# Rescheduling the per-image pipeline of a split-fp16 linear-attention kernel: order of key splits, bias adds, first query split, projection-product banks and semaphores, and the turn-back/finish steps

A Trainium2 kernel in raw Bass, reviewed for correctness before it was run.

## The reference

~~~python
import numpy as np
import jax
import jax.numpy as jnp
def _softmax(x, axis=-1):
    return jax.nn.softmax(x, axis=axis)
def _gelu(x):
    return jax.nn.gelu(x, approximate=True)
def _silu(x):
    return jax.nn.silu(x)
def _sigmoid(x):
    return jax.nn.sigmoid(x)
def _layernorm(x, axis=-1, eps=1e-5):
    m = jnp.mean(x, axis=axis, keepdims=True)
    v = jnp.var(x, axis=axis, keepdims=True)
    return (x - m) / jnp.sqrt(v + eps)
def _scatter_add(tgt, idx, src, axis=0):
    return tgt.at[idx].add(src)
def _segment_sum(src, seg, n):
    return jax.ops.segment_sum(src, seg, n)
kernel_name = 'mk_conv_preact_d1_conv_nchw256_8faacb'
def setup_inputs(seed: int = 0):
    np.random.seed(seed)
    _w = jnp.asarray
    def _rec_inputs():
        import jax
        import jax.numpy as jnp
        _gk = jax.random.key(seed)
        x = -0.0003929 + 0.9999 * jax.random.normal(jax.random.fold_in(_gk, 1), (16, 256, 64, 64), jnp.float32)
        return x
    x = _rec_inputs()
    def _L0_conv_setup():
        import jax, jax.numpy as jnp
        import numpy as np
        EPS = 1e-05
        BN_EPS = 1e-05
        key = jax.random.key(seed)
        ks = jax.random.split(key, 7)
        B, C, H, W = (16, 256, 64, 64)
        return {'x': jax.random.normal(ks[0], (B, C, H, W), dtype=jnp.float32), 'w_qkv': jax.random.normal(ks[1], (3 * C, C), dtype=jnp.float32) * C ** (-0.5), 'w_proj': jax.random.normal(ks[2], (C, C), dtype=jnp.float32) * C ** (-0.5), 'bn_gamma': jax.random.uniform(ks[3], (C,), dtype=jnp.float32, minval=0.5, maxval=1.5), 'bn_beta': jax.random.normal(ks[4], (C,), dtype=jnp.float32) * 0.1, 'bn_mean': jax.random.normal(ks[5], (C,), dtype=jnp.float32) * 0.1, 'bn_var': jax.random.uniform(ks[6], (C,), dtype=jnp.float32, minval=0.5, maxval=1.5)}
    _L0_conv_all = _L0_conv_setup()
    _L0_conv_in = {k: v for k, v in _L0_conv_all.items() if k in ('w_qkv', 'w_proj', 'bn_gamma', 'bn_beta', 'bn_mean', 'bn_var', )}
    del _L0_conv_all
    return {
        "x": x,
        "L0_conv_w_qkv": _L0_conv_in["w_qkv"],
        "L0_conv_w_proj": _L0_conv_in["w_proj"],
        "L0_conv_bn_gamma": _L0_conv_in["bn_gamma"],
        "L0_conv_bn_beta": _L0_conv_in["bn_beta"],
        "L0_conv_bn_mean": _L0_conv_in["bn_mean"],
        "L0_conv_bn_var": _L0_conv_in["bn_var"],
    }
def reference(x, L0_conv_w_qkv, L0_conv_w_proj, L0_conv_bn_gamma, L0_conv_bn_beta, L0_conv_bn_mean, L0_conv_bn_var):
    import jax
    import jax.numpy as jnp
    def _L0_conv_ref(x, w_qkv, w_proj, bn_gamma, bn_beta, bn_mean, bn_var):
        import jax, jax.numpy as jnp
        import numpy as np
        EPS = 1e-05
        BN_EPS = 1e-05
        B, C, H, W = x.shape
        N = H * W
        xf = x.reshape(B, C, N)
        qkv = jnp.einsum('oc,bcn->bon', w_qkv, xf)
        qkv = qkv.reshape(B, C, 3, N).transpose(0, 3, 1, 2)
        q = jax.nn.relu(qkv[..., 0])
        k = jax.nn.relu(qkv[..., 1])
        v = qkv[..., 2]
        v = jnp.concatenate([v, jnp.ones((B, N, 1), dtype=v.dtype)], axis=-1)
        kv = jnp.einsum('bnc,bnv->bcv', k, v)
        out = jnp.einsum('bnc,bcv->bnv', q, kv)
        out = out[..., :-1] / (out[..., -1:] + EPS)
        out = out.transpose(0, 2, 1)
        y = jnp.einsum('oc,bcn->bon', w_proj, out)
        scale = bn_gamma / jnp.sqrt(bn_var + BN_EPS)
        y = (y - bn_mean[:, None]) * scale[:, None] + bn_beta[:, None]
        return y.reshape(B, C, H, W)
    def _gn(v, G=32, eps=1e-5):
        B_, C_, H_, W_ = v.shape
        g = v.reshape(B_, G, C_ // G, H_, W_)
        m = jnp.mean(g, axis=(2, 3, 4), keepdims=True)
        s = jnp.var(g, axis=(2, 3, 4), keepdims=True)
        return ((g - m) / jnp.sqrt(s + eps)).reshape(v.shape)
    def _ln_c(v, eps=1e-6):
        m = jnp.mean(v, axis=1, keepdims=True)
        s = jnp.var(v, axis=1, keepdims=True)
        return (v - m) / jnp.sqrt(s + eps)
    def _ln_t(v, eps=1e-5):
        m = jnp.mean(v, axis=-1, keepdims=True)
        s = jnp.var(v, axis=-1, keepdims=True)
        return (v - m) / jnp.sqrt(s + eps)
    def _to_tokens(v):
        B_, C_, H_, W_ = v.shape
        return v.reshape(B_, C_, H_ * W_).transpose(0, 2, 1)
    def _from_tokens(t, like):
        B_, C_, H_, W_ = like.shape
        return t.transpose(0, 2, 1).reshape(B_, C_, H_, W_)
    x = x + _L0_conv_ref(_gn(x), L0_conv_w_qkv, L0_conv_w_proj, L0_conv_bn_gamma, L0_conv_bn_beta, L0_conv_bn_mean, L0_conv_bn_var)
    return x
_drawn_inputs = setup_inputs
def setup_inputs(seed=0):
    import zlib
    import numpy as np
    out = dict(_drawn_inputs(seed))
    spreads = {}
    factors = {'L0_conv_w_qkv': 3.001, 'L0_conv_w_proj': 3.057, 'L0_conv_bn_var': 3.514}
    for name, (base, spread) in spreads.items():
        noise = np.random.default_rng([zlib.crc32(name.encode()), seed]).standard_normal(out[name].shape)
        drawn = base * np.exp(spread * noise) if base else spread * noise
        out[name] = jnp.asarray(drawn.astype(out[name].dtype))
    for name, factor in factors.items():
        out[name] = (out[name] * factor).astype(out[name].dtype)
    return out
~~~

## The kernel before

This version passed the check below.

~~~python
import concourse.bass as bass
import numpy as np
from concourse import mybir
from contextlib import ExitStack
F32 = mybir.dt.float32
F16 = mybir.dt.float16
ALU = mybir.AluOpType
ACT = mybir.ActivationFunctionType
AX = mybir.AxisListType.X
P = 128
GROUPS = 32
GN_EPS = 1e-5
BN_EPS = 1e-5
ATT_EPS = 1e-5
TINY = 1e-30
def attention_program(nc, x, w_qkv, w_proj, gamma, beta, bn_mean, bn_var, out):
    B, C, HH, WW = x.shape
    N = HH * WW
    H = C // P
    PER = C // GROUPS
    CH = 512
    NCH = N // CH
    PAIR = 2 * P
    NP = N // PAIR
    KAPPA = 1.0 / (4 * N)
    C1 = C + 1
    CB = CH // P
    P1 = P + 1
    TP = P + 16
    xd = x.rearrange("b (h p) y z -> b p h (y z)", p=P)
    od = out.rearrange("b (h p) y z -> b p h (y z)", p=P)
    wqkv_d = w_qkv.rearrange("(h p j) i -> p h (j i)", p=P, j=3)
    wproj_d = w_proj.rearrange("(h p) i -> p h i", p=P)
    ctx = ExitStack()
    with ctx:
        def sb(name, shape, dt=F32):
            return ctx.enter_context(nc.sbuf_tensor(name, shape, dt))
        def sem(name):
            return ctx.enter_context(nc.semaphore(name))
        xs = sb("xs", [P, 2, H, N])
        xsp = sb("xsp", [P, 2, NCH, 2, H, CH], F16)
        xn = sb("xn", [P, 2, H, CH])
        khi = sb("khi", [P, 2, 2, C], F16)
        klo = sb("klo", [P, 2, 2, C], F16)
        xt = sb("xt", [P, NCH, 2, H, CB, TP], F16)
        work = sb("work", [P, 16 * C])
        yt = work[:, 0:8 * C].rearrange("p (s g n c) -> p s g n c", s=2, g=2, n=2)
        q_split = work[:, 8 * C:16 * C].bitcast(F16).rearrange("p (l s h c) -> p l s h c", l=2, s=2, h=H)
        qhi, qlo = q_split[:, 0], q_split[:, 1]
        w3 = work[:, 0:6 * C].rearrange("p (h c) -> p h c", h=H)
        wn = work[:, 6 * C:10 * C].rearrange("p (j h c) -> p j h c", j=2, h=H)
        wp = work[:, 10 * C:12 * C].rearrange("p (h c) -> p h c", h=H)
        wpt = work[:, 12 * C:14 * C].rearrange("p (h c) -> p h c", h=H)
        pv = work[:, 14 * C:16 * C].rearrange("p (h c) -> p h c", h=H)
        rden = sb("rden", [P, 2, 2])
        den = sb("den", [P, 2, 2])
        kx = sb("kx", [P, H, H, P1])
        kxt = sb("kxt", [P, H, C])
        mt = sb("mt", [P, H, 2, C + 2], F16)
        wqh = sb("wqh", [P, H, C], F16)
        wql = sb("wql", [P, H, C], F16)
        wkh = sb("wkh", [P, H, C], F16)
        wkl = sb("wkl", [P, H, C], F16)
        pvt = sb("pvt", [P, H, C])
        ident = sb("ident", [P, P])
        bn = sb("bn", [P, 4, H])
        rmax = sb("rmax", [P, 2, H])
        rinv = sb("rinv", [P, 2, H])
        pmax = sb("pmax", [P, H])
        pinv = sb("pinv", [P, H])
        rr = sb("rr", [P, H])
        rrm = sb("rrm", [P, 1])
        rall = sb("rall", [P, 1])
        rallc = sb("rallc", [P, 1])
        rallinv = sb("rallinv", [P, 1])
        rho = sb("rho", [P, H])
        deps = sb("deps", [P, 1])
        bs = sb("bs", [P, 8, H])
        oscale = sb("oscale", [P, H])
        obias = sb("obias", [P, H])
        bst = sb("bst", [P, H, NCH, 6])
        cst = sb("cst", [P, 32])
        cstT = sb("cstT", [P, 32])
        gsum = sb("gsum", [P, 32 // PER])
        gexp = sb("gexp", [P, 2, 32])
        gdev = sb("gdev", [P, 32])
        gsq = sb("gsq", [P, 32])
        gsum2 = sb("gsum2", [P, 32 // PER])
        gback = sb("gback", [P, 2, 32])
        gvar = sb("gvar", [P, H])
        gstd = sb("gstd", [P, H])
        nr = sb("nr", [P, 4, H])
        gmean = sb("gmean", [P, H])
        grstd = sb("grstd", [P, H])
        ps = ctx.enter_context(nc.psum_tensor("ps", [P, 8, 512], F32))
        def ps_k(slot):
            return ps[:, 4 + 2 * slot, :].rearrange("p (n c) -> p n c", n=2)
        def ps_sum(h):
            return ps[:, h, 0:H * P1].rearrange("p (g c) -> p g c", g=H)
        ps_kxt = ps[:, 4, :].rearrange("p (g c) -> p g c", g=H)
        ps_m = ps[:, 6, :].rearrange("p (h c) -> p h c", h=H)
        s_w3 = sem("s_w3")
        s_wp = sem("s_wp")
        s_w = sem("s_w")
        s_id = sem("s_id")
        s_wabs = sem("s_wabs")
        s_wt = sem("s_wt")
        s_wthi = sem("s_wthi")
        s_wtlo = sem("s_wtlo")
        s_pv = sem("s_pv")
        s_pvn = sem("s_pvn")
        s_rrm = sem("s_rrm")
        s_rall = sem("s_rall")
        s_bnv = sem("s_bnv")
        s_bnsqrt = sem("s_bnsqrt")
        s_consts = sem("s_consts")
        s_set = sem("s_set")
        s_first = [sem(f"s_first{j}") for j in range(NCH)]
        s_load = sem("s_load")
        s_store = sem("s_store")
        s_bst = sem("s_bst")
        s_stat = sem("s_stat")
        s_gvar = sem("s_gvar")
        s_gstd = sem("s_gstd")
        s_xn = sem("s_xn")
        s_xhi = sem("s_xhi")
        s_xlo = sem("s_xlo")
        s_stood = sem("s_stood")
        s_stood_v = sem("s_stood_v")
        s_xt = sem("s_xt")
        s_kx = sem("s_kx")
        s_khi = sem("s_khi")
        s_klo = sem("s_klo")
        s_sum = sem("s_sum")
        s_kx0 = sem("s_kx0")
        s_kx1 = sem("s_kx1")
        s_kxT = sem("s_kxT")
        s_kxt = sem("s_kxt")
        s_m = sem("s_m")
        s_mhi = sem("s_mhi")
        s_mlo = sem("s_mlo")
        s_mk = sem("s_mk")
        s_q = sem("s_q")
        s_qhi = sem("s_qhi")
        s_qlo = sem("s_qlo")
        s_y = sem("s_y")
        s_dsum = sem("s_dsum")
        s_rden = sem("s_rden")
        s_yt = sem("s_yt")
        s_fin = sem("s_fin")
        s_out = sem("s_out")
        s_xb = sem("s_xb")
        SMALL_LOADS = 4
        FIRST_SPLITS = ((3,), (4,), (5,), (6, 7))
        block = ctx.enter_context(nc.Block())
        @block.sync
        def _(sp):
            def load(b, slot, c0, landed=s_load):
                sp.dma_start(xs[:, slot, :, bass.ds(c0, CH)],
                             xd[b, :, :, bass.ds(c0, CH)]).then_inc(landed, 16)
            def transpose(b, j, slot):
                sp.wait_ge(s_xlo, NCH * b + j + 1)
                sp.sem_inc(s_stood, 1)
                if not isinstance(b, int) or b:
                    sp.wait_ge(s_sum, NP * b)
                    sp.sem_inc(s_stood, 1)
                if not isinstance(b, int) or b or j:
                    sp.wait_ge(s_xt, 16 * (NCH * b + j))
                    sp.sem_inc(s_stood, 1)
                sp.dma_start_transpose(xt[:, j].rearrange("p s h n c -> p (s h n) c")[:, :, 0:P],
                                       xsp[:, slot, j].rearrange("p s h c -> p (s h c)")
                                       ).then_inc(s_xt, 16)
            def store(b, j, slot):
                sp.wait_ge(s_out, 2 + H * (b * NCH + j + 1))
                sp.dma_start(od[b, :, :, bass.ds(j * CH, CH)],
                             xs[:, slot, :, bass.ds(j * CH, CH)]).then_inc(s_store, 16)
            sp.dma_start(w3[:, :, :], wqkv_d).then_inc(s_w3, 16)
            for j in range(NCH):
                load(0, 0, j * CH, s_first[j])
            for j in range(NCH):
                transpose(0, j, 0)
                if j:
                    sp.wait_ge(s_load, 16 * j)
                load(1, 1, j * CH)
            with sp.Fori(0, B - 2) as b:
                slot = b & 1
                with sp.Fori(0, NCH) as j:
                    transpose(b + 1, j, 1 - slot)
                    store(b, j, slot)
                    sp.wait_ge(s_load, 16 * (NCH * (b + 1) + j))
                    sp.sem_inc(s_stood, 1)
                    sp.wait_ge(s_store, 16 * (b * NCH + j + 1))
                    load(b + 2, slot, j * CH)
            with sp.Fori(0, NCH) as j:
                transpose(B - 1, j, (B - 1) & 1)
                store(B - 2, j, (B - 2) & 1)
            with sp.Fori(0, NCH) as j:
                store(B - 1, j, (B - 1) & 1)
            sp.wait_ge(s_store, 16 * NCH * B)
        @block.gpsimd
        def _(pool):
            nc.gpsimd.memset(ident[:, :], 0.0).then_inc(s_id, 1)
            pool.wait_ge(s_id, 1)
            nc.gpsimd.affine_select(out=ident[:, :], in_=ident[:, :], compare_op=ALU.not_equal, fill=1.0,
                                    base=0, pattern=[[-1, P]], channel_multiplier=1).then_inc(s_id, 1)
            pool.wait_ge(s_rrm, 1)
            nc.gpsimd.partition_all_reduce(rall[:, :], rrm[:, :], P, bass.bass_isa.ReduceOp.max
                                           ).then_inc(s_rall, 1)
            def split_lo(b, j, slot, buf):
                pool.wait_ge(s_xhi, b * NCH + j + 1)
                nc.gpsimd.tensor_tensor(xsp[:, slot, j, 1], xn[:, buf], xsp[:, slot, j, 0], ALU.subtract
                                        ).then_inc(s_xlo, 1)
            with pool.Fori(0, B) as b:
                with pool.Fori(0, NCH // 2) as i:
                    split_lo(b, 2 * i, b & 1, 0)
                    split_lo(b, 2 * i + 1, b & 1, 1)
        @block.scalar
        def _(act):
            act.dma_start(wp[:, :, :], wproj_d).then_inc(s_wp, 16)
            for n, v in enumerate((gamma, beta, bn_mean, bn_var)):
                act.dma_start(bn[:, n, :], v.rearrange("(h p) -> p h", p=P),
                              allow_slow_non_contiguous=True).then_inc(s_w, 16)
            for n, dst in enumerate((wqh, wkh, wpt)):
                act.wait_ge(s_wt, n + 1)
                nc.scalar.copy(dst[:, :, :], ps[:, 2 + n, :].rearrange("p (g c) -> p g c", g=H)
                               ).then_inc(s_wthi, 1)
            act.sem_inc(s_yt, 1)
            act.wait_ge(s_bnv, 1)
            nc.scalar.activation(bs[:, 1, :], bs[:, 0, :], ACT.Sqrt).then_inc(s_bnsqrt, 1)
            def group_std(b):
                act.wait_ge(s_gvar, b + 1)
                nc.scalar.activation(gstd[:, :], gvar[:, :], ACT.Sqrt).then_inc(s_gstd, 1)
            def split_hi(b, j, slot, buf):
                act.wait_ge(s_xn, b * NCH + j + 1)
                nc.scalar.copy(xsp[:, slot, j, 0], xn[:, buf]).then_inc(s_xhi, 1)
            def k_hi(b, t, slot):
                act.wait_ge(s_kx, b * NP + t + 1)
                if not isinstance(t, int) or t >= 2:
                    act.wait_ge(s_sum, b * NP + t - 1)
                nc.scalar.activation(khi[:, slot], ps_k(slot), ACT.Relu).then_inc(s_khi, 1)
            def add_bias(b, j, slot):
                act.wait_ge(s_xlo, b * NCH + j + 1)
                for h in range(H):
                    last = nc.scalar.activation(xs[:, slot, h, bass.ds(j * CH, CH)],
                                                xs[:, slot, h, bass.ds(j * CH, CH)],
                                                ACT.Identity, bias=obias[:, h:h + 1], scale=1.0)
                last.then_inc(s_xb, 1)
            def q_hi(b, j, h, slot):
                act.wait_ge(s_q, H * (b * NCH + j) + h + 1)
                nc.scalar.activation(qhi[:, slot, h, :], ps[:, 2 + h, :], ACT.Relu).then_inc(s_qhi, 1)
            def divide(b, j, g, slot):
                act.wait_ge(s_rden, 2 * (b * NCH + j) + g + 1)
                for n in range(2):
                    last = nc.scalar.activation(yt[:, slot, g, n, :], ps[:, 4 + 2 * g + n, 0:C], ACT.Copy,
                                                scale=rden[:, g, n:n + 1])
                last.then_inc(s_yt, 1)
            def image(b, prepare, first=False):
                slot, other = b & 1, 1 - (b & 1)
                for t in range(2):
                    if t:
                        k_hi(b, t, t)
                        if not first:
                            split_hi(b, NCH - 1, slot, 1)
                    if first:
                        for j in FIRST_SPLITS[t]:
                            split_hi(0, j, 0, j % 2)
                add_bias(b, 0, slot)
                if first:
                    for t in range(2, 4):
                        k_hi(b, t, t % 2)
                        for j in FIRST_SPLITS[t]:
                            split_hi(0, j, 0, j % 2)
                    add_bias(b, 1, slot)
                with act.Fori(2 if first else 1, NCH - 1) as i:
                    k_hi(b, 2 * i, 0)
                    k_hi(b, 2 * i + 1, 1)
                    add_bias(b, i, slot)
                if prepare:
                    group_std(b + 1)
                k_hi(b, NP - 2, 0)
                k_hi(b, NP - 1, 1)
                add_bias(b, NCH - 1, slot)
                act.wait_ge(s_sum, NP * (b + 1))
                nc.scalar.activation(kx[:, 0], ps_sum(0), ACT.Copy,
                                     scale=rho[:, 0:1]).then_inc(s_kx0, 1)
                q_hi(b, 0, 0, 0)
                q_hi(b, 0, 1, 0)
                q_hi(b, 1, 0, 1)
                act.wait_ge(s_m, b + 1)
                nc.scalar.copy(mt[:, :, 0, 0:C], ps_m).then_inc(s_mhi, 1)
                q_hi(b, 1, 1, 1)
                divide(b, 0, 0, 0)
                divide(b, 0, 1, 0)
                def chunk(j, odd):
                    q_hi(b, j + 1, 0, 1 - odd)
                    if prepare:
                        split_hi(b + 1, j - 1, other, 1 - odd)
                    divide(b, j, 0, odd)
                    q_hi(b, j + 1, 1, 1 - odd)
                    divide(b, j, 1, odd)
                with act.Fori(0, NCH // 2 - 1) as i:
                    chunk(2 * i + 1, 1)
                    chunk(2 * i + 2, 0)
                divide(b, NCH - 1, 0, 1)
                divide(b, NCH - 1, 1, 1)
                if prepare:
                    split_hi(b + 1, NCH - 2, other, 0)
                    k_hi(b + 1, 0, 0)
            group_std(0)
            split_hi(0, 0, 0, 0)
            split_hi(0, 1, 0, 1)
            k_hi(0, 0, 0)
            split_hi(0, 2, 0, 0)
            act.wait_ge(s_wt, 4)
            nc.scalar.copy(pvt[:, :, :], ps[:, 7, :].rearrange("p (g c) -> p g c", g=H)
                           ).then_inc(s_wthi, 1)
            act.wait_ge(s_consts, 1)
            image(0, True, first=True)
            with act.Fori(1, B - 1) as b:
                image(b, True)
            image(B - 1, False)
        @block.vector
        def _(dve):
            set_up = [0]
            def step(ins):
                set_up[0] += 1
                ins.then_inc(s_set, 1)
                dve.wait_ge(s_set, set_up[0])
            V = nc.vector
            for n in range(2):
                V.memset(xt[:, n * NCH // 2:(n + 1) * NCH // 2].rearrange("p j s h n c -> p (j s h n) c")[:, :, P:P1],
                         1.0).then_inc(s_out, 1)
            def weights_scale():
                dve.wait_ge(s_w3, 16)
                for h in range(H):
                    step(V.tensor_reduce(rmax[:, :, h], w3[:, h, 0:2 * C].rearrange("p (j i) -> p j i", j=2),
                                         AX, ALU.max, apply_absolute_value=True))
                step(V.tensor_scalar_max(rmax[:, :, :], rmax[:, :, :], TINY))
                step(V.reciprocal(rinv[:, :, :], rmax[:, :, :]))
                for j in range(2):
                    for h in range(H):
                        V.tensor_scalar(wn[:, j, h, :], w3[:, h, j * C:(j + 1) * C], rinv[:, j, h:h + 1], None,
                                        ALU.mult).then_inc(s_wabs, 1)
                step(V.tensor_tensor(rr[:, :], rmax[:, 0, :], rmax[:, 1, :], ALU.mult))
                V.tensor_reduce(rrm[:, :], rr[:, :], AX, ALU.max).then_inc(s_rrm, 1)
            def batch_variance():
                dve.wait_ge(s_w, 16 * SMALL_LOADS)
                V.tensor_scalar(bs[:, 0, :], bn[:, 3, :], BN_EPS, None, ALU.add).then_inc(s_bnv, 1)
            def split_weights():
                for n, (hi, lo) in enumerate(((wqh, wql), (wkh, wkl))):
                    dve.wait_ge(s_wthi, n + 1)
                    V.tensor_tensor(lo[:, :, :], ps[:, 2 + n, :].rearrange("p (g c) -> p g c", g=H),
                                    hi[:, :, :], ALU.subtract).then_inc(s_wtlo, 1)
            def projection():
                dve.wait_ge(s_pv, 1)
                ps_pv = ps[:, 5, :].rearrange("p (h c) -> p h c", h=H)
                step(V.tensor_reduce(pmax[:, :], ps_pv, AX, ALU.max, apply_absolute_value=True))
                step(V.tensor_scalar_max(pmax[:, :], pmax[:, :], TINY))
                step(V.reciprocal(pinv[:, :], pmax[:, :]))
                for h in range(H):
                    V.tensor_scalar(pv[:, h, :], ps_pv[:, h, :], pinv[:, h:h + 1], None,
                                    ALU.mult).then_inc(s_pvn, 1)
            def vectors():
                dve.wait_ge(s_bnsqrt, 1)
                step(V.reciprocal(bs[:, 2, :], bs[:, 1, :]))
                newton(V, step, bs[:, 2, :], bs[:, 0, :], bs[:, 3, :], bs[:, 4, :], bs[:, 5, :])
                step(V.tensor_tensor(bs[:, 6, :], bs[:, 5, :], bn[:, 0, :], ALU.mult))
                step(V.tensor_tensor(bs[:, 7, :], bs[:, 6, :], bn[:, 2, :], ALU.mult))
                step(V.tensor_tensor(obias[:, :], bn[:, 1, :], bs[:, 7, :], ALU.subtract))
                step(V.tensor_tensor(oscale[:, :], pmax[:, :], bs[:, 6, :], ALU.mult))
                dve.wait_ge(s_rall, 1)
                step(V.tensor_scalar_max(rallc[:, :], rall[:, :], TINY))
                step(V.reciprocal(rallinv[:, :], rallc[:, :]))
                step(V.tensor_scalar(rho[:, :], rr[:, :], rallinv[:, 0:1], KAPPA, ALU.mult, ALU.mult))
                V.tensor_scalar(deps[:, :], rallinv[:, :], ATT_EPS * KAPPA, None, ALU.mult).then_inc(s_consts, 1)
                dve.wait_ge(s_consts, 1)
            def channel_stats(slot, j, h):
                V.bn_stats(bst[:, h, j, :], xs[:, slot, h, bass.ds(j * CH, CH)]).then_inc(s_bst, 1)
            STAT_STEPS = 17
            def group_stats(b):
                done = [0]
                def step(ins, read_next=True):
                    done[0] += 1
                    ins.then_inc(s_stat, 1)
                    if read_next:
                        dve.wait_ge(s_stat, STAT_STEPS * b + done[0])
                def first():
                    dve.wait_ge(s_bst, H * NCH * (b + 1))
                    step(V.memset(cst[:, 2 * H:], 0.0), False)
                    for h in range(H):
                        step(V.bn_aggr(cst[:, 2 * h:2 * h + 2], bst[:, h, :, :].rearrange("p n s -> p (n s)")),
                             h == H - 1)
                    step(V.transpose(cstT[:, :], cst[:, :]))
                    groups = "p (g e) -> p g e"
                    step(V.reduce_sum(gsum[:, :], cstT[:, :].rearrange(groups, e=PER), AX))
                    step(V.tensor_scalar(gexp[:, 0, :].rearrange(groups, e=PER),
                                         gsum[:, :].unsqueeze(2).to_broadcast([P, 32 // PER, PER]),
                                         1.0 / PER, None, ALU.mult))
                def second():
                    groups = "p (g e) -> p g e"
                    step(V.tensor_tensor(gdev[:, :], cstT[:, :], gexp[:, 0, :], ALU.subtract))
                    step(V.tensor_tensor(gsq[:, :], gdev[:, :], gdev[:, :], ALU.mult))
                    step(V.reduce_sum(gsum2[:, :], gsq[:, :].rearrange(groups, e=PER), AX))
                    step(V.tensor_scalar(gexp[:, 1, :].rearrange(groups, e=PER),
                                         gsum2[:, :].unsqueeze(2).to_broadcast([P, 32 // PER, PER]),
                                         1.0 / PER, None, ALU.mult))
                    step(V.transpose(gback[:, :, :].rearrange("p s c -> p (s c)"),
                                     gexp[:, :, :].rearrange("p s c -> p (s c)")))
                    step(V.tensor_copy(gmean[:, :], gback[:, 0, 0:2 * H:2]))
                    V.scalar_tensor_tensor(gvar[:, :], gback[:, 0, 1:2 * H:2], GN_EPS, gback[:, 1, 0:2 * H:2],
                                           ALU.add, ALU.add).then_inc(s_gvar, 1)
                def third():
                    dve.wait_ge(s_gstd, b + 1)
                    step(V.reciprocal(nr[:, 0, :], gstd[:, :]))
                    newton(V, step, nr[:, 0, :], gvar[:, :], nr[:, 1, :], nr[:, 2, :], grstd[:, :])
                    assert done[0] == STAT_STEPS
                return first, second, third
            def normalise(b, j, slot, buf):
                if not isinstance(b, int) or b > 0 or not isinstance(j, int) or j >= 2:
                    dve.wait_ge(s_xlo, b * NCH + j - 1)
                    dve.sem_inc(s_stood_v, 1)
                for h in range(H):
                    last = V.tensor_scalar(xn[:, buf, h, :], xs[:, slot, h, bass.ds(j * CH, CH)],
                                           gmean[:, h:h + 1], grstd[:, h:h + 1], ALU.subtract, ALU.mult)
                last.then_inc(s_xn, 1)
            def k_lo(b, t, slot):
                dve.wait_ge(s_khi, b * NP + t + 1)
                V.scalar_tensor_tensor(klo[:, slot], ps_k(slot), 0.0, khi[:, slot],
                                       ALU.max, ALU.subtract).then_inc(s_klo, 1)
            def q_lo(b, j, h, slot):
                dve.wait_ge(s_qhi, H * (b * NCH + j) + h + 1)
                V.scalar_tensor_tensor(qlo[:, slot, h, :], ps[:, 2 + h, :], 0.0, qhi[:, slot, h, :],
                                       ALU.max, ALU.subtract).then_inc(s_qlo, 1)
            def denominators(b, j, g):
                pair = 2 * (b * NCH + j) + g
                dve.wait_ge(s_y, pair + 1)
                V.tensor_scalar(den[:, g, :], ps[:, 4 + 2 * g:6 + 2 * g, C], deps[:, 0:1], None,
                                ALU.add).then_inc(s_dsum, 1)
                dve.wait_ge(s_dsum, pair + 1)
                V.reciprocal(rden[:, g, :], den[:, g, :]).then_inc(s_rden, 1)
            def finish(b, j, slot):
                dve.wait_ge(s_fin, b * NCH + j + 1)
                for h in range(H):
                    V.scalar_tensor_tensor(xs[:, slot, h, bass.ds(j * CH, CH)], ps[:, h, :], oscale[:, h:h + 1],
                                           xs[:, slot, h, bass.ds(j * CH, CH)], ALU.mult, ALU.add
                                           ).then_inc(s_out, 1)
            def image(b, prepare, first=False):
                slot, other = b & 1, 1 - (b & 1)
                for t in range(4):
                    if t:
                        k_lo(b, t, t % 2)
                    if t == 1 and not first:
                        normalise(b, NCH - 1, slot, 1)
                    if first:
                        for j in FIRST_SPLITS[t]:
                            normalise(0, j, 0, j % 2)
                with dve.Fori(0, NCH // 2) as i:
                    for n in range(2):
                        k_lo(b, 2 * i + 4 + n, n)
                        if prepare:
                            dve.wait_ge(s_load, 16 * (NCH * b + 2 * i + n + 1))
                            dve.sem_inc(s_stood_v, 1)
                            for h in range(H):
                                channel_stats(other, 2 * i + n, h)
                stages = group_stats(b + 1) if prepare else ()
                for n in range(4):
                    k_lo(b, NP - 4 + n, n % 2)
                    if prepare and n < 3:
                        stages[n]()
                dve.wait_ge(s_sum, NP * (b + 1))
                V.tensor_scalar(kx[:, 1], ps_sum(1), rho[:, 1:2], None, ALU.mult).then_inc(s_kx1, 1)
                dve.wait_ge(s_kx0, b + 1)
                dve.wait_ge(s_kx1, b + 1)
                V.tensor_copy(mt[:, :, 0, C:C1], kx[:, :, 0, P:P1]).then_inc(s_mk, 1)
                dve.wait_ge(s_mk, b + 1)
                V.tensor_tensor(mt[:, :, 1, C:C1], kx[:, :, 0, P:P1], mt[:, :, 0, C:C1], ALU.subtract)
                q_lo(b, 0, 0, 0)
                dve.wait_ge(s_kxT, b + 1)
                V.tensor_copy(kxt[:, :, :], ps_kxt).then_inc(s_kxt, 1)
                q_lo(b, 0, 1, 0)
                q_lo(b, 1, 0, 1)
                dve.wait_ge(s_mhi, b + 1)
                V.tensor_tensor(mt[:, :, 1, 0:C], ps_m, mt[:, :, 0, 0:C], ALU.subtract).then_inc(s_mlo, 1)
                q_lo(b, 1, 1, 1)
                denominators(b, 0, 0)
                denominators(b, 0, 1)
                dve.wait_ge(s_xb, NCH * (b + 1))
                if prepare:
                    normalise(b + 1, 0, other, 0)
                def chunk(j, odd):
                    q_lo(b, j + 1, 0, 1 - odd)
                    denominators(b, j, 0)
                    if prepare:
                        normalise(b + 1, j, other, odd)
                    finish(b, j - 1, slot)
                    q_lo(b, j + 1, 1, 1 - odd)
                    denominators(b, j, 1)
                with dve.Fori(0, NCH // 2 - 1) as i:
                    chunk(2 * i + 1, 1)
                    chunk(2 * i + 2, 0)
                denominators(b, NCH - 1, 0)
                denominators(b, NCH - 1, 1)
                finish(b, NCH - 2, slot)
                if prepare:
                    k_lo(b + 1, 0, 0)
                finish(b, NCH - 1, slot)
            weights_scale()
            for j in range(NCH):
                dve.wait_ge(s_first[j], 16)
                for h in range(H):
                    channel_stats(0, j, h)
                if j == 0:
                    split_weights()
                if j == NCH // 2:
                    batch_variance()
            for stage in group_stats(0):
                stage()
            for j in range(2):
                normalise(0, j, 0, j % 2)
            projection()
            vectors()
            normalise(0, 2, 0, 0)
            k_lo(0, 0, 0)
            image(0, True, first=True)
            with dve.Fori(1, B - 1) as b:
                image(b, True)
            image(B - 1, False)
        @block.tensor
        def _(pe):
            T = nc.tensor
            def halves(src):
                return src.rearrange("p h (g c) -> p h g c", g=H)
            def turn(bank, src):
                dst = ps[:, bank, :].rearrange("p (g c) -> p g c", g=H)
                for g in range(H):
                    for h in range(H):
                        last = T.transpose(dst[:, g, h * P:(h + 1) * P], src[:, h, g, :], ident[:, :])
                return last
            pe.wait_ge(s_id, 2)
            pe.wait_ge(s_wabs, 2)
            turn(2, halves(wn[:, 0])).then_inc(s_wt, 1)
            pe.wait_ge(s_wabs, 4)
            turn(3, halves(wn[:, 1])).then_inc(s_wt, 1)
            pe.wait_ge(s_wp, 16)
            turn(4, halves(wp)).then_inc(s_wt, 1)
            pe.wait_ge(s_wthi, 3)
            for h in range(H):
                for g in range(H):
                    last = T.matmul(ps[:, 5, h * C:(h + 1) * C], wpt[:, g, h * P:(h + 1) * P],
                                    w3[:, g, 2 * C:3 * C], start=(g == 0), stop=(g == H - 1))
            last.then_inc(s_pv, 1)
            pe.wait_ge(s_wtlo, 2)
            def keys(b, j, slot):
                if slot == 0:
                    pe.wait_ge(s_xlo, b * NCH + j + 1)
                x_hi, x_lo = xsp[:, b & 1, j, 0], xsp[:, b & 1, j, 1]
                for n in range(2):
                    at = slice((2 * slot + n) * P, (2 * slot + n + 1) * P)
                    k_out = ps_k(slot)[:, n, :]
                    for g in range(H):
                        T.matmul(k_out, x_hi[:, g, at], wkh[:, g, :], start=(g == 0), stop=False)
                        T.matmul(k_out, x_hi[:, g, at], wkl[:, g, :], start=False, stop=False)
                        last = T.matmul(k_out, x_lo[:, g, at], wkh[:, g, :], start=False, stop=(g == H - 1))
                last.then_inc(s_kx, 1)
            def sums(b, j, slot, first=False, final=False):
                if first:
                    pe.wait_ge(s_out, 1 + H * NCH * b)
                if slot == 0:
                    pe.wait_ge(s_xt, 16 * (b * NCH + j + 1))
                pe.wait_ge(s_klo, b * NP + 2 * j + slot + 1)
                for n in range(2):
                    ones = xt[:, j, 0, :, 2 * slot + n, 0:P1]
                    lo = xt[:, j, 1, :, 2 * slot + n, 0:P]
                    for h in range(H):
                        if first and n == 0 and h == 1:
                            pe.wait_ge(s_out, 2 + H * NCH * b)
                        kh, kl = khi[:, slot, n, h * P:(h + 1) * P], klo[:, slot, n, h * P:(h + 1) * P]
                        T.matmul(ps_sum(h), kh, ones, start=(first and n == 0), stop=False)
                        T.matmul(ps_sum(h)[:, :, 0:P], kh, lo, start=False, stop=False)
                        last = T.matmul(ps_sum(h), kl, ones, start=False, stop=(final and n == 1))
                last.then_inc(s_sum, 1)
            def queries(img, j, h):
                for g in range(H):
                    hi, lo = xsp[:, img, j, 0, g], xsp[:, img, j, 1, g]
                    wh, wl = wqh[:, g, h * P:(h + 1) * P], wql[:, g, h * P:(h + 1) * P]
                    T.matmul(ps[:, 2 + h, :], wh, hi, start=(g == 0), stop=False)
                    T.matmul(ps[:, 2 + h, :], wh, lo, start=False, stop=False)
                    last = T.matmul(ps[:, 2 + h, :], wl, hi, start=False, stop=(g == H - 1))
                last.then_inc(s_q, 1)
            def outputs(b, j, g, slot):
                for n in range(2):
                    acc = ps[:, 4 + 2 * g + n, 0:C1]
                    at = slice((2 * g + n) * P, (2 * g + n + 1) * P)
                    for h in range(H):
                        mh, ml = mt[:, h, 0, 0:C1], mt[:, h, 1, 0:C1]
                        T.matmul(acc, qhi[:, slot, h, at], mh, start=(h == 0), stop=False)
                        T.matmul(acc, qhi[:, slot, h, at], ml, start=False, stop=False)
                        last = T.matmul(acc, qlo[:, slot, h, at], mh, start=False, stop=(h == H - 1))
                last.then_inc(s_y, 1)
            def turn_back(b, j, slot):
                pe.wait_ge(s_yt, 1 + 2 * (b * NCH + j + 1))
                for h in range(H):
                    for n in range(4):
                        last = T.transpose(ps[:, h, n * P:(n + 1) * P],
                                           yt[:, slot, n // 2, n % 2, h * P:(h + 1) * P], ident[:, :])
                last.then_inc(s_fin, 1)
            def image(b, last_image=False):
                img = b & 1
                keys(b, 0, 1)
                for n in range(2):
                    sums(b, 0, n, first=(n == 0))
                    keys(b, 1, n)
                with pe.Fori(1, NCH - 1) as j:
                    for n in range(2):
                        sums(b, j, n)
                        keys(b, j + 1, n)
                sums(b, NCH - 1, 0)
                sums(b, NCH - 1, 1, final=True)
                queries(img, 0, 0)
                queries(img, 0, 1)
                pe.wait_ge(s_kx0, b + 1)
                pe.wait_ge(s_kx1, b + 1)
                turn(4, kx[:, :, :, 0:P]).then_inc(s_kxT, 1)
                pe.wait_ge(s_qlo, H * (b * NCH) + 1)
                queries(img, 1, 0)
                pe.wait_ge(s_wthi, 4)
                pe.wait_ge(s_kxt, b + 1)
                for h in range(H):
                    for g in range(H):
                        last = T.matmul(ps_m[:, h, :], kxt[:, g, h * P:(h + 1) * P], pvt[:, g, :],
                                        start=(g == 0), stop=(g == H - 1))
                last.then_inc(s_m, 1)
                pe.wait_ge(s_qlo, H * (b * NCH) + 2)
                queries(img, 1, 1)
                pe.wait_ge(s_mlo, b + 1)
                pe.wait_ge(s_qlo, H * (b * NCH + 1))
                outputs(b, 0, 0, 0)
                outputs(b, 0, 1, 0)
                def chunk(j, odd):
                    pe.wait_ge(s_qlo, H * (b * NCH + j) + 1)
                    queries(img, j + 1, 0)
                    pe.wait_ge(s_qlo, H * (b * NCH + j + 1))
                    pe.wait_ge(s_yt, 2 * (b * NCH + j))
                    outputs(b, j, 0, odd)
                    pe.wait_ge(s_out, 2 + H * (b * NCH + j - 1))
                    turn_back(b, j - 1, 1 - odd)
                    queries(img, j + 1, 1)
                    outputs(b, j, 1, odd)
                with pe.Fori(0, NCH // 2 - 1) as i:
                    chunk(2 * i + 1, 1)
                    chunk(2 * i + 2, 0)
                end = b * NCH + NCH
                pe.wait_ge(s_qlo, H * end)
                pe.wait_ge(s_yt, 2 * (end - 1))
                outputs(b, NCH - 1, 0, 1)
                pe.wait_ge(s_yt, 1 + 2 * (end - 1))
                outputs(b, NCH - 1, 1, 1)
                pe.wait_ge(s_out, 2 + H * (end - 2))
                turn_back(b, NCH - 2, 0)
                if not last_image:
                    pe.wait_ge(s_yt, 2 * NCH * (b + 1))
                    keys(b + 1, 0, 0)
                pe.wait_ge(s_out, 2 + H * (b * NCH + NCH - 1))
                turn_back(b, NCH - 1, 1)
            keys(0, 0, 0)
            pe.wait_ge(s_pvn, 2)
            turn(7, halves(pv)).then_inc(s_wt, 1)
            with pe.Fori(0, B - 1) as b:
                image(b)
            image(B - 1, last_image=True)
def newton(V, step, r, v, t1, t2, res):
    step(V.tensor_tensor(t1, r, r, ALU.mult))
    step(V.tensor_tensor(t2, t1, v, ALU.mult))
    step(V.tensor_scalar(t1, t2, -0.5, 1.5, ALU.mult, ALU.add))
    step(V.tensor_tensor(res, r, t1, ALU.mult))
_INS = ["x", "L0_conv_w_qkv", "L0_conv_w_proj", "L0_conv_bn_gamma", "L0_conv_bn_beta", "L0_conv_bn_mean",
        "L0_conv_bn_var"]
def kernel(**inputs):
    import concourse.bacc as bacc
    from concourse.bass_utils import run_bass_kernel_spmd
    nc = bacc.Bacc("TRN2", target_bir_lowering=False, num_devices=1)
    arrays, args = {}, []
    for name in _INS:
        a = np.ascontiguousarray(inputs[name])
        arrays[f"in_{name}"] = a
        args.append(nc.dram_tensor(f"in_{name}", a.shape, mybir.dt.from_np(a.dtype), kind="ExternalInput").ap())
    out = nc.dram_tensor("out_0", arrays["in_x"].shape, F32, kind="ExternalOutput").ap()
    attention_program(nc, *args, out)
    r = run_bass_kernel_spmd(nc, [arrays], core_ids=[0])
    return r.results[0]["out_0"]
~~~

## The change

The change shortens stalls between the key/sum phase and the query/output phase of each image. It issues the first query product one pair early and spreads the first image's splits and bias adds differently. It gives each half of the M product its own PSUM bank and its own semaphore step, so that copying one half overlaps computing the other. In the output loop the PE runs both output groups before turning the previous chunk back, and the wait for free turn-back banks moves inside `turn_back`, one per bank.

~~~diff
--- before.py
+++ after.py
@@ -97,9 +97,9 @@
             return ps[:, 4 + 2 * slot, :].rearrange("p (n c) -> p n c", n=2)
         def ps_sum(h):
             return ps[:, h, 0:H * P1].rearrange("p (g c) -> p g c", g=H)
         ps_kxt = ps[:, 4, :].rearrange("p (g c) -> p g c", g=H)
-        ps_m = ps[:, 6, :].rearrange("p (h c) -> p h c", h=H)
+        ps_m = ps[:, 6:6 + H, 0:C]
         s_w3 = sem("s_w3")
         s_wp = sem("s_wp")
         s_w = sem("s_w")
         s_id = sem("s_id")
@@ -150,9 +150,9 @@
         s_fin = sem("s_fin")
         s_out = sem("s_out")
         s_xb = sem("s_xb")
         SMALL_LOADS = 4
-        FIRST_SPLITS = ((3,), (4,), (5,), (6, 7))
+        FIRST_SPLITS = ((3,), (4,), (5,), (6,), (7,))
         block = ctx.enter_context(nc.Block())
         @block.sync
         def _(sp):
             def load(b, slot, c0, landed=s_load):
@@ -255,40 +255,45 @@
                                                 scale=rden[:, g, n:n + 1])
                 last.then_inc(s_yt, 1)
             def image(b, prepare, first=False):
                 slot, other = b & 1, 1 - (b & 1)
-                for t in range(2):
-                    if t:
-                        k_hi(b, t, t)
-                        if not first:
-                            split_hi(b, NCH - 1, slot, 1)
-                    if first:
-                        for j in FIRST_SPLITS[t]:
+                if first:
+                    for t, chunks in enumerate(FIRST_SPLITS):
+                        if t:
+                            k_hi(b, t, t % 2)
+                        for j in chunks:
                             split_hi(0, j, 0, j % 2)
-                add_bias(b, 0, slot)
-                if first:
-                    for t in range(2, 4):
-                        k_hi(b, t, t % 2)
-                        for j in FIRST_SPLITS[t]:
-                            split_hi(0, j, 0, j % 2)
+                    add_bias(b, 0, slot)
+                    k_hi(b, 5, 1)
                     add_bias(b, 1, slot)
-                with act.Fori(2 if first else 1, NCH - 1) as i:
+                else:
+                    k_hi(b, 1, 1)
+                    k_hi(b, 2, 0)
+                    split_hi(b, NCH - 1, slot, 1)
+                    add_bias(b, 0, slot)
+                    k_hi(b, 3, 1)
+                    add_bias(b, 1, slot)
+                late = 1 if first else 0
+                with act.Fori(2 + late, NCH - 1) as i:
                     k_hi(b, 2 * i, 0)
                     k_hi(b, 2 * i + 1, 1)
-                    add_bias(b, i, slot)
+                    add_bias(b, i - late, slot)
                 if prepare:
                     group_std(b + 1)
                 k_hi(b, NP - 2, 0)
+                if first:
+                    add_bias(b, NCH - 2, slot)
                 k_hi(b, NP - 1, 1)
-                add_bias(b, NCH - 1, slot)
+                q_hi(b, 0, 0, 0)
                 act.wait_ge(s_sum, NP * (b + 1))
                 nc.scalar.activation(kx[:, 0], ps_sum(0), ACT.Copy,
                                      scale=rho[:, 0:1]).then_inc(s_kx0, 1)
-                q_hi(b, 0, 0, 0)
                 q_hi(b, 0, 1, 0)
+                add_bias(b, NCH - 1, slot)
                 q_hi(b, 1, 0, 1)
-                act.wait_ge(s_m, b + 1)
-                nc.scalar.copy(mt[:, :, 0, 0:C], ps_m).then_inc(s_mhi, 1)
+                for h in range(H):
+                    act.wait_ge(s_m, H * b + h + 1)
+                    nc.scalar.copy(mt[:, h, 0, 0:C], ps_m[:, h]).then_inc(s_mhi, 1)
                 q_hi(b, 1, 1, 1)
                 divide(b, 0, 0, 0)
                 divide(b, 0, 1, 0)
                 def chunk(j, odd):
@@ -451,9 +456,9 @@
                         k_lo(b, t, t % 2)
                     if t == 1 and not first:
                         normalise(b, NCH - 1, slot, 1)
                     if first:
-                        for j in FIRST_SPLITS[t]:
+                        for j in FIRST_SPLITS[t] + (FIRST_SPLITS[t + 1] if t == 3 else ()):
                             normalise(0, j, 0, j % 2)
                 with dve.Fori(0, NCH // 2) as i:
                     for n in range(2):
                         k_lo(b, 2 * i + 4 + n, n)
@@ -466,22 +471,24 @@
                 for n in range(4):
                     k_lo(b, NP - 4 + n, n % 2)
                     if prepare and n < 3:
                         stages[n]()
+                q_lo(b, 0, 0, 0)
                 dve.wait_ge(s_sum, NP * (b + 1))
                 V.tensor_scalar(kx[:, 1], ps_sum(1), rho[:, 1:2], None, ALU.mult).then_inc(s_kx1, 1)
                 dve.wait_ge(s_kx0, b + 1)
                 dve.wait_ge(s_kx1, b + 1)
                 V.tensor_copy(mt[:, :, 0, C:C1], kx[:, :, 0, P:P1]).then_inc(s_mk, 1)
                 dve.wait_ge(s_mk, b + 1)
                 V.tensor_tensor(mt[:, :, 1, C:C1], kx[:, :, 0, P:P1], mt[:, :, 0, C:C1], ALU.subtract)
-                q_lo(b, 0, 0, 0)
                 dve.wait_ge(s_kxT, b + 1)
                 V.tensor_copy(kxt[:, :, :], ps_kxt).then_inc(s_kxt, 1)
                 q_lo(b, 0, 1, 0)
                 q_lo(b, 1, 0, 1)
-                dve.wait_ge(s_mhi, b + 1)
-                V.tensor_tensor(mt[:, :, 1, 0:C], ps_m, mt[:, :, 0, 0:C], ALU.subtract).then_inc(s_mlo, 1)
+                for h in range(H):
+                    dve.wait_ge(s_mhi, H * b + h + 1)
+                    V.tensor_tensor(mt[:, h, 1, 0:C], ps_m[:, h], mt[:, h, 0, 0:C], ALU.subtract
+                                    ).then_inc(s_mlo, 1)
                 q_lo(b, 1, 1, 1)
                 denominators(b, 0, 0)
                 denominators(b, 0, 1)
                 dve.wait_ge(s_xb, NCH * (b + 1))
@@ -491,11 +498,11 @@
                     q_lo(b, j + 1, 0, 1 - odd)
                     denominators(b, j, 0)
                     if prepare:
                         normalise(b + 1, j, other, odd)
-                    finish(b, j - 1, slot)
                     q_lo(b, j + 1, 1, 1 - odd)
                     denominators(b, j, 1)
+                    finish(b, j - 1, slot)
                 with dve.Fori(0, NCH // 2 - 1) as i:
                     chunk(2 * i + 1, 1)
                     chunk(2 * i + 2, 0)
                 denominators(b, NCH - 1, 0)
@@ -599,8 +606,9 @@
                 last.then_inc(s_y, 1)
             def turn_back(b, j, slot):
                 pe.wait_ge(s_yt, 1 + 2 * (b * NCH + j + 1))
                 for h in range(H):
+                    pe.wait_ge(s_out, 1 + h + H * (b * NCH + j))
                     for n in range(4):
                         last = T.transpose(ps[:, h, n * P:(n + 1) * P],
                                            yt[:, slot, n // 2, n % 2, h * P:(h + 1) * P], ident[:, :])
                 last.then_inc(s_fin, 1)
@@ -614,10 +622,10 @@
                     for n in range(2):
                         sums(b, j, n)
                         keys(b, j + 1, n)
                 sums(b, NCH - 1, 0)
+                queries(img, 0, 0)
                 sums(b, NCH - 1, 1, final=True)
-                queries(img, 0, 0)
                 queries(img, 0, 1)
                 pe.wait_ge(s_kx0, b + 1)
                 pe.wait_ge(s_kx1, b + 1)
                 turn(4, kx[:, :, :, 0:P]).then_inc(s_kxT, 1)
@@ -628,12 +636,12 @@
                 for h in range(H):
                     for g in range(H):
                         last = T.matmul(ps_m[:, h, :], kxt[:, g, h * P:(h + 1) * P], pvt[:, g, :],
                                         start=(g == 0), stop=(g == H - 1))
-                last.then_inc(s_m, 1)
+                    last.then_inc(s_m, 1)
                 pe.wait_ge(s_qlo, H * (b * NCH) + 2)
                 queries(img, 1, 1)
-                pe.wait_ge(s_mlo, b + 1)
+                pe.wait_ge(s_mlo, H * (b + 1))
                 pe.wait_ge(s_qlo, H * (b * NCH + 1))
                 outputs(b, 0, 0, 0)
                 outputs(b, 0, 1, 0)
                 def chunk(j, odd):
@@ -641,12 +649,12 @@
                     queries(img, j + 1, 0)
                     pe.wait_ge(s_qlo, H * (b * NCH + j + 1))
                     pe.wait_ge(s_yt, 2 * (b * NCH + j))
                     outputs(b, j, 0, odd)
-                    pe.wait_ge(s_out, 2 + H * (b * NCH + j - 1))
+                    queries(img, j + 1, 1)
+                    pe.wait_ge(s_yt, 1 + 2 * (b * NCH + j))
+                    outputs(b, j, 1, odd)
                     turn_back(b, j - 1, 1 - odd)
-                    queries(img, j + 1, 1)
-                    outputs(b, j, 1, odd)
                 with pe.Fori(0, NCH // 2 - 1) as i:
                     chunk(2 * i + 1, 1)
                     chunk(2 * i + 2, 0)
                 end = b * NCH + NCH
@@ -654,14 +662,12 @@
                 pe.wait_ge(s_yt, 2 * (end - 1))
                 outputs(b, NCH - 1, 0, 1)
                 pe.wait_ge(s_yt, 1 + 2 * (end - 1))
                 outputs(b, NCH - 1, 1, 1)
-                pe.wait_ge(s_out, 2 + H * (end - 2))
                 turn_back(b, NCH - 2, 0)
                 if not last_image:
                     pe.wait_ge(s_yt, 2 * NCH * (b + 1))
                     keys(b + 1, 0, 0)
-                pe.wait_ge(s_out, 2 + H * (b * NCH + NCH - 1))
                 turn_back(b, NCH - 1, 1)
             keys(0, 0, 0)
             pe.wait_ge(s_pvn, 2)
             turn(7, halves(pv)).then_inc(s_wt, 1)
~~~

## The check

The check is the build for the chip, then a run in the instruction-level simulator with its race detector on. The run must end, and the outputs must be finite and agree with the reference within bounds. The ways it can end:

A. it passes
B. a data race: two accesses to the same memory (SBUF, PSUM or DRAM) that nothing orders, a PSUM bank conflict among them
C. a semaphore race: a wait that different increments can meet, or an increment or clear that is not ordered with a wait and can change what the wait sees
D. deadlock or hang: instructions wait on each other for ever, whether the build finds the cycle, the simulator stops, or the run times out
E. NaN or inf turns up in an output or on the way
F. wrong values: finite, but they differ from the reference by more than the check allows
G. a read of memory that was never written or still holds another tile's data, or an access out of bounds
H. the build refuses the kernel: no space, an operand or instruction that the hardware rules do not allow, or a check of the builder such as low-precision accumulation
I. the chip stops the program with an error

## The review, before the run

Constants: B=16, H=2, NCH=8, NP=16. Write J = 8b+j.

**turn_back and s_out (banks 0 and 1).** This place deserves the least trust, because the outer waits were deleted. `s_out` starts at 2 from the two memsets and gains 2 per `finish`, all from DVE in order. After `finish` J-1 has done h=0 it stands at 2+2(J-1)+1 = 1+2J, and after h=1 at 2+2J. `pe.wait_ge(s_out, 1 + h + H * (b * NCH + j))` asks for exactly these before writing bank h. At j=0 the banks held `ps_sum`, and the PE has already waited on `s_kx0` and `s_kx1`.

**Outputs before turn_back (banks 4-7).** `s_yt` starts at 1. The wait for 2J covers divide(J-1,0), so banks 4/5 are free. The new wait for 1+2J covers divide(J-1,1), so banks 6/7 are free; previously that wait sat inside the earlier `turn_back`. The same waits protect `den` and `rden`.

**yt reuse.** divide(j) overwrites the slot that turn_back(j-2) reads. It needs outputs(j,0), and turn_back(j-2) still comes earlier on the PE, at the end of chunk j-1. The tail and the next image keep this order: turn_back(6) and turn_back(7) precede the next image's outputs.

**qhi/qlo reuse.** `q_hi` for chunk j+1 overwrites the slot outputs(j-1) used. queries(j+1,0) follows both of those outputs.

**Cycle in the output loop.** turn_back(j-1) needs finish(j-2), the last item of DVE chunk j-1. That needs turn_back(j-2), the last item of PE chunk j-1. denominators(j,1) needs outputs(j,1), which no longer depends on finish(j-2). After the loop, turn_back(6) needs finish(5), and turn_back(7) needs finish(6). The chain closes.

**ps_m in banks 6 and 7.** Bank 6 was last `ps_k(1)`; k_lo 15 is known through `s_klo`. Bank 7 was last read by the previous image's divide(7,1), known through `s_yt`, or for image 0 by the `pvt` copy (`s_wthi` ≥ 4). `s_m`, `s_mhi` and `s_mlo` each rise by 2 per image. Waits are `H*b+h+1`, `H*b+h+1` and `H*(b+1)`. ACT reads bank 6 while the PE writes bank 7; DVE reads a bank only after ACT's copy. outputs(0,1) waits for both `s_mlo` steps.

**Early queries(0,0).** Bank 2 is free because the PE waited for `s_qlo` ≥ `H * end`, or `s_wtlo` in image 0. The open sums are in banks 0/1, so the new start flag does not touch them. `q_hi` and `q_lo` move ahead of the `s_sum` wait together. They need only queries(0,0), issued after sums t=14, and k_lo 15 precedes `q_lo` on DVE. The aliased `work` regions, `wn` and `wpt`, have been consumed by then.

**Key and bias order.** First image: k_hi runs 1-4 around the splits, then 5, then 6-13 in `Fori(3,7)`, then 14 and 15. Biases are 0, 1, 2-5, 6, 7. Other images: k_hi 1, 2, 3, 4-13, 14, 15; biases 0, 1, 2-6, 7. Each gives eight `s_xb` steps, and DVE's wait comes before any finish.

**Delayed splits.** split_hi(b,7) now follows k_hi 2, which needs sums t=0 and chunk 1, never chunk 7. In image 0, split 7 follows k_hi 4, which needs sums t=2 and transpose 1. DVE still normalises 6 and 7 after k_lo 3. normalise(0,7) needs `s_xlo` ≥ 6, chunk 5, split after k_hi 2. The transpose, store and load chain on SP still advances.

**Other checks.** khi reuse keeps its `s_sum` t-1 wait. add_bias waits on `s_xlo`, so normalise has read xs. Slices stay within one bank, dtypes do not change, and the arithmetic is the same, so numerics should hold. No new uninitialised read appears.

Chances: A 87%, B 4%, C 2%, D 3%, E 0.5%, F 1.5%, G 0.5%, H 1%, I 0.5%.
Forecast: A

## The result

The version passed the check.

## An earlier try

An earlier version of this change failed with a data race:

~~~text
PsumBankConflict: PSUM bank conflict (core 0): Activation READ(ps) and the earlier PE WRITE(ps) both use PSUM bank 6, partitions 0-31, and nothing orders them: the earlier instruction is PE instruction #430 and engine Activation is only synchronized with PE instructions through #428. Two engines may not access one 2048-byte PSUM bank within the same 32-partition quadrant at the same time, reads included and whether or not their bytes overlap (here partitions 0-127 on PE and 0-127 on Activation): the bank is one single-ported RAM per partition and the hardware does not arbitrate. On trn2 the NEFF runs to completion and NRT reports TRAINIUM_NC_ERROR_TYPE_PSUM_COLLISION (NRT_EXEC_COMPLETED_WITH_ERR, code 1004), a colliding read can return corrupted data and a colliding Activation or DVE write is mostly dropped; measured for every pairing of a PE write, an Activation read or write and a DVE read or write in one block, clean across quadrants and across banks. Order the two with a semaphore wait, or put them on different banks. (neuron-cc's scheduler fences such pairs, in a pass concourse does not run; Tile serializes the accesses to each PSUM bank.)
[cut]
~~~

From that version to this one:

~~~diff
--- before.py
+++ after.py
@@ -98,7 +98,7 @@
         def ps_sum(h):
             return ps[:, h, 0:H * P1].rearrange("p (g c) -> p g c", g=H)
         ps_kxt = ps[:, 4, :].rearrange("p (g c) -> p g c", g=H)
-        ps_m = ps[:, 6, :].rearrange("p (h c) -> p h c", h=H)
+        ps_m = ps[:, 6:6 + H, 0:C]
         s_w3 = sem("s_w3")
         s_wp = sem("s_wp")
         s_w = sem("s_w")
~~~

## Which parts matter

Each of these was run through the same check:

- the change without its part at lines 259 to 290 (from `for t in range(2):`) of the kernel before: deadlocked ("DeadlockException: Deadlock detected! / simulate(): machine quiescent with 6 timeline(s) still parked — deadlock: /   core 0 I-108: parked on SemWait { wait: SyncWait { sync_type: semaphore, id: 132, ant_name: Some("s_xlo"), wait_mode: sem_ge_imm, wait_value: Some(8), wait_reg: None }, receive_overhead_ns: 0 }")
- the change without its part at lines 482 to 498 (from `dve.wait_ge(s_mhi, b + 1)`) of the kernel before: read memory that it had not written, or went out of bounds ("RuntimeError: Attempt to read data for sbuf tensor mt (id: 17) accessed memory that's partially uninitialized")
- the change without its part at lines 603 to 635 (from `for n in range(4):`) of the kernel before: read memory that it had not written, or went out of bounds ("RuntimeError: Attempt to read data for sbuf tensor mt (id: 17) accessed memory that's partially uninitialized")

## Why

**Banks of the M product.** This is the place that an earlier try decides. ACT now copies half h after `act.wait_ge(s_m, H * b + h + 1)`, while the PE may still be writing the other half. With `ps_m = ps[:, 6, :].rearrange(...)` both halves sat in bank 6, and that version failed with "PsumBankConflict", a PE write against an Activation read on bank 6. Its "only synchronized with PE instructions through #428" fits the first half's increment, and #430 fits the second half's matmuls. The columns were disjoint, but that does not help within one bank.

`ps_m = ps[:, 6:6 + H, 0:C]` gives bank 6 to h=0 and bank 7 to h=1. It was the only difference between the failed version and this one. Bank 7 is free by then. In image 0 the PE waits for `s_wthi` ≥ 4, the `pvt` copy. Later, `turn_back` of the previous image's last chunk has waited for that image's last `divide`.

**Counts of s_m, s_mhi and s_mlo.** Each rises twice per image, and three engines must agree on it. Two partial runs show what happens when one does not.

- With the old DVE part, the wait `s_mhi` ≥ b+1 is met after ACT's first copy, yet one subtraction reads both halves of `mt`. The run ended on "sbuf tensor mt (id: 17) accessed memory that's partially uninitialized".
- With the old PE part, `s_m` rises once in image 0. ACT copies half 0 and then waits for 2. DVE raises `s_mlo` to 1, which meets the old PE wait `b + 1`. `outputs(0, 0, 0, 0)` then reaches the unwritten half of `mt`. The same error was reported.

The present wait `pe.wait_ge(s_mlo, H * (b + 1))` requires both halves. The same wait keeps `outputs(b, 0, 1, 0)` from overwriting banks 6 and 7 before DVE has read them.

**First image's splits.** `FIRST_SPLITS` now has five entries. ACT walks all five with `enumerate`, and DVE adds the fifth at t == 3, so both handle chunks 3 to 7. The old ACT part indexed only entries 0 to 3, so `split_hi` for chunk 7 was missing. `s_xhi` stayed at 7 and GpSimd could not raise `s_xlo` to 8.

The partial run reported a wait for `s_xlo` at 8. The message names no engine. By code order it fits SP's `transpose(0, 7)`. SP's `load` of chunk 7 for image 1 stands behind that transpose, so `s_load` stays at 112. DVE then waits for 128, and ACT and PE wait on DVE.

**turn_back and s_out.** The outer waits are gone, and `pe.wait_ge(s_out, 1 + h + H * (b * NCH + j))` replaces them. `s_out` starts at 2 and `finish` adds one per bank in order. For J = 8b+j of at least 1 the values 1+2J and 2+2J are therefore reached exactly when finish J-1 has read bank 0 and bank 1.

In the loop, `outputs(b, j, 1, odd)` now precedes `turn_back(b, j - 1, 1 - odd)`. It therefore needs its own wait `1 + 2 * (b * NCH + j)` on `s_yt`, which stands above it. Dropping that wait would let the PE write banks 6 and 7 during ACT's `divide` (not run).

**Early queries.** `queries(img, 0, 0)` writes bank 2, while the open sums are in banks 0 and 1, so its start flag leaves them alone. The earlier image's bank 2 readers are covered by `pe.wait_ge(s_qlo, H * end)`.

**Not settled.** The old PE part also removed the new `s_out` waits and the early queries, but the run stopped at `mt` first. The new output order, the `s_out` waits and the early queries were never removed alone. For them the evidence is the counting above and the clean run of the whole.

## On a chip

The skill page on PSUM says a real bank collision ends with status 1004 and that colliding reads mostly return wrong data, so the orderings above must also hold under chip timing; the simulator's race detector found no unordered pair in this version. No chip run and no timing is shown, so whether the rescheduling shortens any stall is open.

## The review in hindsight

The forecast was right. The deciding step was the paragraph on `ps_m`: "ACT reads bank 6 while the PE writes bank 7". It tied the finer semaphore to a separate bank for each half, which is the very line that separates this version from the earlier failure. It also checked that all three semaphores rise by 2 with matching waits, and the two partial runs fail where those counts disagree.

The place of the first image's last splits on ACT and DVE was also worked out, and the deadlocked partial run shows that a missing split stops the kernel.

The review gave the least trust to `s_out` in `turn_back`. Its arithmetic there holds, but no run isolates that place. The risks that runs did show lay in the M product and in the first image's splits, which the review treated as ordinary items, though it closed them correctly.

## What to carry to other kernels

When one semaphore step is split into one per half so that a consumer can start early, check that the halves lie in different PSUM banks; the skill page on PSUM says that disjoint columns of one bank still collide within a 32-partition quadrant. Then recount every increment and wait of that semaphore chain on all engines, because one stale count can let a reader start after only half the data. When a table of work items is shared by two engines, check that both walk every entry, since one skipped entry can stop the whole pipeline.
